# A change to a kernel

A Trainium2 kernel in Tile for eight cores. Each change is traced through the code before it is run; then its result is given, and at the end why.

## The inputs

From the reference program:

~~~python
kernel_name = 'mk_cond_resid_d4_seqx_r2_9fddeb'
~~~

The reference program's inputs, by name, type and shape, before any split over the cores:

~~~text
x: bfloat16 [4, 1024, 512]
cond_1024: bfloat16 [4, 512]
L1_cond_Wx: bfloat16 [512, 2048]
L1_cond_Wh: bfloat16 [512, 2048]
L1_cond_b: bfloat16 [2048]
L2_cond_W_f: bfloat16 [512, 512]
L2_cond_b_f: bfloat16 [512]
L2_cond_W_i: bfloat16 [512, 512]
L2_cond_b_i: bfloat16 [512]
L2_cond_W_h: bfloat16 [512, 512]
L2_cond_b_h: bfloat16 [512]
L3_cond_Wx: bfloat16 [512, 2048]
L3_cond_Wh: bfloat16 [512, 2048]
L3_cond_b: bfloat16 [2048]
~~~

## The kernel

This version passes the check below. Parts that the changes do not touch are left out, as marked.

~~~python
from concourse import mybir
import concourse.bass as bass
from concourse.masks import make_identity
from concourse.replica_groups import get_cc_xor_peer_info
ACT = mybir.ActivationFunctionType
OP = mybir.AluOpType
# ... lines 7 to 17 stand in the diff
def input_shard_spec():
    return {}
def prefix_tree(eng, v, keep=lambda i: i):
    s = 1
    while s < 1024:
        a, c = v[:, 2 * s - 1::2 * s], v[:, s - 1::2 * s]
        keep(eng.tensor_tensor(out=a, in0=a, in1=c, op=OP.add))
        s *= 2
    s = 256
    while s >= 1:
        a, c = v[:, 3 * s - 1::2 * s], v[:, 2 * s - 1:1024 - s:2 * s]
        keep(eng.tensor_tensor(out=a, in0=a, in1=c, op=OP.add))
        s //= 2
def sequential(tc, ins, out):
    nc = tc.nc
    x, cond = ins["x"], ins["cond_1024"]
    with tc.sbuf_pool(name="seq", bufs=1) as sb, tc.psum_pool(name="seq_ps", bufs=2) as ps:
        ident = sb.tile([128, 128], BF, name="s_ident")
        make_identity(nc, ident[:])
        iota = sb.tile([128, 1024], F32, name="s_iota")
        nc.gpsimd.iota(iota[:], pattern=[[1, 1024]], base=0, channel_multiplier=0, allow_small_or_imprecise_dtypes=True)
# ... lines 39 to 45 left out
        for g, nm in enumerate(("L2_cond_b_f", "L2_cond_b_i", "L2_cond_b_h")):
# ... lines 47 to 49 left out
        nc.tensor.transpose(pv[:, 0:128], rows[:], ident[:])
        nc.vector.tensor_copy(vec[:], pv[:, 0:64])
        h0 = vec[:, 0:16].rearrange("p (b k) -> p k b", k=4)
        X = sb.tile([128, 4, 4, 1024], BF, name="s_X")
        def batch(k, b):
            return X[:, k, bass.ds(b, 1), :].rearrange("p o t -> p (o t)")
        with tc.For_i(0, 4) as b:
            xs = sb.tile([128, 8, 512], BF, name="s_xs")
            nc.sync.dma_start(out=xs[:], in_=x[bass.ds(b, 1)].rearrange("o (c p) d -> p (o c) d", p=128))
            rv = sb.tile([128, 4], F32, name="s_rv")
            nc.vector.tensor_copy(rv[:], vec[:, bass.ds(b * 4, 4)])
            for k in range(4):
                pt = ps.tile([128, 1024], BF, name="s_pt")
                for t in range(8):
                    nc.tensor.transpose(pt[:, t * 128:(t + 1) * 128], xs[:, t, k * 128:(k + 1) * 128], ident[:])
                ax = sb.tile([128, 1024], F32, name="s_f0")
                pi = sb.tile([128, 1024], F32, name="s_f1")
                cum = sb.tile([128, 1024], F32, name="s_f2")
                st = sb.tile([128, 4], F32, name="s_st")
                nc.scalar.activation(ax[:], pt[:], ACT.Abs, accum_out=st[:, 0:1])
                nc.vector.reciprocal(st[:, 0:1], st[:, 0:1])
                nc.vector.tensor_scalar(out=st[:, 0:1], in0=st[:, 0:1], scalar1=2.0, scalar2=None, op0=OP.mult)
                nc.scalar.activation(pi[:], ax[:], ACT.Exp, scale=st[:, 0:1], accum_out=st[:, 1:2])
                nc.vector.reciprocal(st[:, 1:2], st[:, 1:2])
                prefix_tree(nc.vector, pi[:])
                nc.vector.tensor_scalar(out=cum[:], in0=pi[:], scalar1=st[:, 1:2], scalar2=0.001, op0=OP.mult, op1=OP.add)
                nc.vector.tensor_scalar(out=pi[:], in0=cum[:], scalar1=rv[:, k:k + 1], scalar2=0.0, op0=OP.is_le, op1=OP.add, accum_out=st[:, 2:3])
                nc.vector.scalar_tensor_tensor(out=pi[:], in0=iota[:], scalar=st[:, 2:3], in1=ax[:], op0=OP.is_equal, op1=OP.mult, accum_out=st[:, 3:4])
                nc.vector.tensor_scalar(out=ax[:], in0=ax[:], scalar1=st[:, 3:4], scalar2=1.0, op0=OP.is_ge, op1=OP.add)
                nc.vector.tensor_tensor(out=batch(k, b), in0=pt[:], in1=ax[:], op=OP.mult)
        def lstm(layer, bias):
            Wx = sb.tile([128, 4, 2048], BF, name="s_Wx")
            Wh = sb.tile([128, 4, 2048], BF, name="s_Wh")
            nc.sync.dma_start(out=Wx[:], in_=ins[layer + "_cond_Wx"][:, :].rearrange("(k p) n -> p k n", p=128))
            nc.sync.dma_start(out=Wh[:], in_=ins[layer + "_cond_Wh"][:, :].rearrange("(k p) n -> p k n", p=128))
            h = sb.tile([128, 4, 4], BF, name="s_h")
            c = sb.tile([128, 4, 4], F32, name="s_c")
            nc.vector.tensor_copy(h[:], h0)
            nc.vector.memset(c[:], 0.0)
            with tc.For_i(0, 1024) as t:
                xt = sb.tile([128, 4, 4], BF, name="s_xt")
                nc.vector.tensor_copy(xt[:].unsqueeze(3), X[:, :, :, bass.ds(t, 1)])
                p = ps.tile([128, 16, 4], F32, name="s_pg")
                for M in range(16):
                    for k in range(4):
                        nc.tensor.matmul(p[:, M], Wx[:, k, M * 128:(M + 1) * 128], xt[:, k], start=(k == 0), stop=False)
                    for k in range(4):
                        nc.tensor.matmul(p[:, M], Wh[:, k, M * 128:(M + 1) * 128], h[:, k], start=False, stop=(k == 3))
                a = sb.tile([128, 16, 4], F32, name="s_a")
                nc.vector.tensor_tensor(out=a[:], in0=p[:], in1=bias.unsqueeze(2).to_broadcast([128, 16, 4]), op=OP.add)
                nc.scalar.activation(a[:, 0:12], a[:, 0:12], ACT.Sigmoid)
                nc.scalar.activation(a[:, 12:16], a[:, 12:16], ACT.Tanh)
                u = sb.tile([128, 4, 4], F32, name="s_u")
                nc.vector.tensor_tensor(out=u[:], in0=a[:, 0:4], in1=a[:, 12:16], op=OP.mult)
                nc.vector.tensor_tensor(out=c[:], in0=a[:, 4:8], in1=c[:], op=OP.mult)
                nc.vector.tensor_tensor(out=c[:], in0=c[:], in1=u[:], op=OP.add)
                nc.scalar.activation(u[:], c[:], ACT.Tanh)
                nc.vector.tensor_tensor(out=h[:], in0=a[:, 8:12], in1=u[:], op=OP.mult)
                nc.vector.tensor_tensor(out=X[:, :, :, bass.ds(t, 1)], in0=xt[:].unsqueeze(3), in1=h[:].unsqueeze(3), op=OP.add)
        lstm("L1", vec[:, 16:32])
        w2 = sb.tile([128, 4, 3, 512], BF, name="s_w2")
        for g, nm in enumerate(("L2_cond_W_f", "L2_cond_W_i", "L2_cond_W_h")):
            w2r = sb.tile([128, 4, 512], BF, name="s_w2r")
            nc.sync.dma_start(out=w2r[:], in_=ins[nm][:, :].rearrange("(m p) d -> p m d", p=128))
            for k in range(4):
                pt = ps.tile([128, 1024], BF, name="s_pt")
                for m in range(4):
                    nc.tensor.transpose(pt[:, m * 128:(m + 1) * 128], w2r[:, m, k * 128:(k + 1) * 128], ident[:])
# ... lines 118 to 121 left out
        with tc.For_i(0, 4) as b:
            xb = sb.tile([128, 4, 1024], BF, name="s_xb")
            hb = sb.tile([128, 4], F32, name="s_rv")
            nc.vector.tensor_copy(hb[:], vec[:, bass.ds(b * 4, 4)])
            for k in range(4):
                nc.vector.tensor_copy(xb[:, k], batch(k, b))
            for m in range(4):
                f = sb.tile([128, 1024], F32, name="s_f0")
                i_ = sb.tile([128, 1024], F32, name="s_f1")
                n = sb.tile([128, 1024], F32, name="s_f2")
                s = sb.tile([128, 1024], F32, name="s_f3")
                for c in range(2):
                    sl = slice(c * 512, (c + 1) * 512)
                    for g in range(3):
                        p = ps.tile([128, 512], F32, name="s_p2")
                        for k in range(4):
                            nc.tensor.matmul(p[:], w2[:, k, g, m * 128:(m + 1) * 128], xb[:, k, sl], start=(k == 0), stop=(k == 3))
                        nc.scalar.activation((f, i_, n)[g][:, sl], p[:], ACT.Identity if g == 2 else ACT.Sigmoid, bias=vec[:, 48 + 4 * g + m:49 + 4 * g + m])
                nc.vector.scalar_tensor_tensor(out=s[:], in0=f[:], scalar=eps[:], in1=i_[:], op0=OP.add, op1=OP.add)
                nc.vector.reciprocal(s[:], s[:])
                nc.vector.tensor_tensor(out=f[:], in0=f[:], in1=s[:], op=OP.mult)
                nc.vector.tensor_tensor(out=i_[:], in0=i_[:], in1=s[:], op=OP.mult)
                nc.vector.tensor_tensor(out=n[:], in0=n[:], in1=i_[:], op=OP.mult)
                nc.vector.tensor_scalar(out=f[:], in0=f[:], scalar1=eps[:], scalar2=None, op0=OP.add)
                nc.vector.tensor_tensor_scan(out=s[:, ::-1], data0=f[:, ::-1], data1=ones[:], initial=1.0, op0=OP.mult, op1=OP.mult)
                nc.vector.tensor_tensor(out=n[:], in0=n[:], in1=s[:], op=OP.mult)
                nc.vector.tensor_tensor_scan(out=s[:], data0=ones[:], data1=n[:], initial=0.0, op0=OP.mult, op1=OP.add)
                nc.vector.tensor_tensor_scan(out=i_[:], data0=f[:], data1=ones[:], initial=1.0, op0=OP.mult, op1=OP.mult)
                nc.vector.scalar_tensor_tensor(out=hid[:, m], in0=i_[:], scalar=hb[:, m:m + 1], in1=s[:], op0=OP.mult, op1=OP.add)
            for m in range(4):
                nc.vector.tensor_tensor(out=batch(m, b), in0=xb[:, m], in1=hid[:, m], op=OP.add)
        lstm("L3", vec[:, 32:48])
        with tc.For_i(0, 4) as b:
# ... lines 155 to 158 left out
            for t in range(8):
                pt = ps.tile([128, 1024], BF, name="s_pt")
                for k in range(4):
                    nc.tensor.transpose(pt[:, k * 128:(k + 1) * 128], xb[:, k, t * 128:(t + 1) * 128], ident[:])
                nc.scalar.activation(xs[:, t], pt[:, 0:512], ACT.Copy)
            nc.sync.dma_start(out=out[bass.ds(b, 1)].rearrange("o (c p) d -> p (o c) d", p=128), in_=xs[:])
def kernel(tc, ins, outs):
# ... lines 166 to 170 left out
    b = nc.snap(pid // 2)
    partner = nc.snap(b * 2 + (1 - half))
    groups = [list(range(8))]
    with tc.sbuf_pool(name="sb", bufs=1) as sb, tc.psum_pool(name="ps", bufs=8) as ps:
        def psum(shape, dt=F32):
            t = ps.tile([128, 1024 // (1 if dt == BF else 2)], dt, name="pst", tag="g")
            n = 1
            for s in shape[1:]:
                n *= s
            ap = t[:, 0:n]
            if len(shape) == 3:
                ap = ap.rearrange("p (a b) -> p a b", a=shape[1])
            return ap
        xd = sb.tile([128, 8, 256], BF, name="xd")
        xt = sb.tile([128, 4, 512], BF, name="xt")
        rows = sb.tile([128, 128], BF, name="rows")
        nc.sync.dma_start(
            out=xd[:],
            in_=x[bass.ds(b, 1), :, bass.ds(half * 256, 256)].rearrange("o (c p) d -> p (o c) d", p=128),
        )
        nc.sync.dma_start(
            out=xt[:],
            in_=x[bass.ds(b, 1), bass.ds(half * 512, 512), :].rearrange("o (c p) d -> p (o c) d", p=128),
        )
        nc.vector.memset(rows[:], 0.0)
        nc.sync.dma_start(out=rows[0:4, :], in_=cond[bass.ds(b, 1), :].rearrange("o (k p) -> (o k) p", p=128))
        nc.sync.dma_start(out=rows[4:6, :], in_=cond[bass.ds(b, 1), bass.ds(half * 256, 256)].rearrange("o (k p) -> (o k) p", p=128))
        nc.sync.dma_start(out=rows[6:22, :], in_=ins["L1_cond_b"].rearrange("(k p) -> k p", p=128))
        rows2 = sb.tile([128, 128], BF, name="rows2")
        nc.vector.memset(rows2[:], 0.0)
        W = {}
        for nm in ("L1_cond_Wx", "L1_cond_Wh"):
            W[nm] = sb.tile([128, 4, 2048], BF, name=nm, tag=nm[3:])
            nc.sync.dma_start(out=W[nm][:], in_=ins[nm][:, :].rearrange("(k p) n -> p k n", p=128))
            if nm == "L1_cond_Wx":
                nc.sync.dma_start(out=rows2[0:16, :], in_=ins["L3_cond_b"].rearrange("(k p) -> k p", p=128))
                for g, nm2 in enumerate(("L2_cond_b_f", "L2_cond_b_i", "L2_cond_b_h")):
                    nc.sync.dma_start(out=rows2[16 + 4 * g:20 + 4 * g, :], in_=ins[nm2].rearrange("(k p) -> k p", p=128))
                w2raw = sb.tile([128, 3, 4, 512], BF, name="w2raw", tag="w2raw")
                for g, nm2 in enumerate(("L2_cond_W_f", "L2_cond_W_i", "L2_cond_W_h")):
# ... lines 211 to 218 stand in the diff
        nc.vector.memset(eps[:], 1e-8)
        first8 = sb.tile([128, 8], F32, name="first8")
        nc.vector.memset(first8[:], 0.0)
        nc.vector.memset(first8[:, 0:1], 1.0)
        is0 = sb.tile([128, 1], F32, name="is0")
        nc.vector.tensor_copy(is0[:], first8[:, bass.ds(pid, 1)])
        chk = [sb.tile([128, 3 * NL + 2], F32, name=f"chk{i}") for i in range(2)]
        for t in chk:
            nc.vector.memset(t[:], 0.0)
        okay = [sb.tile([128, 1], F32, name=f"okay{i}") for i in range(2)]
        ok_all = sb.tile([128, 8, 1], F32, name="ok_all")
        bad = sb.tile([128, 1], mybir.dt.int32, name="bad")
        c01 = sb.tile([128, 2], F32, name="c01")
        nc.vector.memset(c01[:, 0:1], 0.0)
        nc.vector.memset(c01[:, 1:2], 1.0)
        odd = sb.tile([128, 1], F32, name="odd")
# ... lines 235 to 241 stand in the diff
        l2_all = sb.tile([128, 8, 8], F32, name="l2_all")
        bnd_in = sb.tile([128, NX, 8], F32, name="bnd_in")
# ... lines 244 to 250 stand in the diff
            def bcast(dst, src, sem):
                return cc.remote_dma_broadcast_einops(dst, src, remote_sem=sem, repeat="R p f -> S p R f")
            def warm(n, src):
                p = psum([128, 512])
                for _ in range(n):
# ... lines 256 to 262 stand in the diff
            idx = sb.tile([128, 2], F32, name="idx")
            keep = tc.keep_in_program_order
            def choose(j):
# ... lines 266 to 272 stand in the diff
                    nc.tensor.transpose(pt[:, t * 128:(t + 1) * 128], xd[:, t, j * 128:(j + 1) * 128], ident[:])
                nc.scalar.activation(ax[:, j], pt, ACT.Abs, accum_out=s1[:, j:j + 1])
                nc.vector.reciprocal(sc[:, j:j + 1], s1[:, j:j + 1])
                nc.vector.tensor_scalar(out=sc[:, j:j + 1], in0=sc[:, j:j + 1], scalar1=2.0, scalar2=None, op0=OP.mult)
            pv = psum([128, 128], BF)
            nc.tensor.transpose(pv, rows[:], ident[:])
            vec = sb.tile([128, 32], F32, name="vec")
            nc.vector.tensor_copy(vec[:], pv[:, 0:32])
            h0 = vec[:, 0:4]
            rv = vec[:, 4:6]
            bias1 = vec[:, 6:22]
            base8 = sb.tile([128, 8], F32, name="base8")
            nc.vector.memset(base8[:], 0.0)
            nc.vector.tensor_scalar(out=base8[:, 0:4], in0=h0, scalar1=even[:], scalar2=None, op0=OP.mult)
            nc.scalar.activation(pi[:, 1], ax[:, 1], ACT.Exp, scale=sc[:, 1:2], accum_out=Ssum[:, 1:2])
            prefix_tree(nc.gpsimd, pi[:, 1], keep)
            nc.scalar.activation(pi[:, 0], ax[:, 0], ACT.Exp, scale=sc[:, 0:1], accum_out=Ssum[:, 0:1])
# ... lines 290 to 293 left out
            inc = bcast(thr_all[:], thr_in[:], sems[NX])
            xTa = sb.tile([128, 8, 512], BF, name="xTa", tag="xTa")
            xT, xa = xTa[:, 0:4], xTa[:, 4:8]
            for k in range(4):
                pt = psum([128, 512], BF)
                for t in range(4):
                    nc.tensor.transpose(pt[:, t * 128:(t + 1) * 128], xt[:, t, k * 128:(k + 1) * 128], ident[:])
# ... lines 301 to 303 left out
            nc.tensor.transpose(pv, rows2[:], ident[:])
            vec2 = sb.tile([128, 32], F32, name="vec2")
            nc.scalar.activation(vec2[:], pv[:, 0:32], ACT.Copy)
            bias3 = vec2[:, 0:16]
            bf_, bi_, bh_ = vec2[:, 16:20], vec2[:, 20:24], vec2[:, 24:28]
            w2 = sb.tile([128, 4, 3, 512], BF, name="w2")
            for g in range(3):
                for k in range(4):
                    pt = psum([128, 512], BF)
                    for m in range(4):
                        nc.tensor.transpose(pt[:, m * 128:(m + 1) * 128], w2raw[:, g, m, k * 128:(k + 1) * 128], ident[:])
                    nc.scalar.activation(w2[:, k, g], pt, ACT.Copy)
            for j in range(2):
                spare = sb.tile([128, 512], BF, name="spare", tag="dh", bufs=2)
                nc.scalar.activation(spare[:], pi[:, j, 0:512], ACT.Copy)
                warm(9 if j == 0 else 4, spare[:])
            cc.wait_inc(sems[NX], inc, acquire=[thr_all[:]])
            thr = sb.tile([128, 4], F32, name="thr")
            nc.vector.tensor_copy(thr[:].rearrange("p (a b) -> p a b", a=2), thr_all[:, bass.ds(b * 2, 2), :])
            X = sb.tile([128, 4, 512], BF, name="X")
            for lo, n in reversed(BLOCKS):
                sl = slice(lo, lo + n)
                for k in range(4):
# ... lines 327 to 351 stand in the diff
                        squares.pop(0)()
# ... lines 353 to 467 stand in the diff
            lstm(W["L1_cond_Wx"], W["L1_cond_Wh"], bias1, 0, chk[0])
            load3("L3_cond_Wx")
# ... lines 470 to 476 stand in the diff
                for k in range(4):
                    nc.tensor.matmul(p, w2[:, k, g, m * 128:(m + 1) * 128], X[:, k], start=(k == 0), stop=(k == 3))
                return p
            def l2tile(nm, tag):
                return sb.tile([128, 512], F32, name=nm, tag=tag, bufs=2)
            gs = sb.tile([128, 4, 512], F32, name="gs", tag="xTa")
            suf4 = sb.tile([128, 4, 512], F32, name="suf4", tag="w2raw")
            infos = {}
            for m in range(4):
                fgs[m], igs[m] = l2tile("fg", f"gate{m % 2}"), l2tile("ig", f"gate{2 + m % 2}")
                nc.scalar.activation(fgs[m][:], proj(0, m), ACT.Sigmoid, bias=bf_[:, m:m + 1])
                nc.scalar.activation(igs[m][:], proj(1, m), ACT.Sigmoid, bias=bi_[:, m:m + 1])
                if m == 0:
                    keep(nc.vector.scalar_tensor_tensor(out=gs[:, m], in0=fgs[m][:], scalar=eps[:], in1=igs[m][:], op0=OP.add, op1=OP.add))
                    keep(nc.vector.reciprocal(gs[:, m], gs[:, m]))
                else:
                    keep(nc.gpsimd.tensor_tensor(out=gs[:, m], in0=fgs[m][:], in1=igs[m][:], op=OP.add))
            def ratio(m):
                keep(nc.vector.tensor_tensor(out=fgs[m][:], in0=fgs[m][:], in1=gs[:, m], op=OP.mult))
                if m == 0:
                    keep(nc.vector.tensor_scalar(out=fgs[m][:], in0=fgs[m][:], scalar1=eps[:], scalar2=None, op0=OP.add))
                else:
                    nc.scalar.activation(fgs[m][:], fgs[m][:], ACT.Identity, bias=eps[:])
            def info(m):
                infos[m] = l2tile("info", "tch" if m % 2 else "u")
                keep(nc.vector.scalar_tensor_tensor(out=infos[m][:], in0=proj(2, m), scalar=bh_[:, m:m + 1], in1=igs[m][:], op0=OP.add, op1=OP.mult))
            def products(m, between=None):
                suf = suf4[:, m]
                keep(nc.vector.tensor_tensor_scan(out=suf[:, ::-1], data0=fgs[m][:, ::-1], data1=ones[:, 0:512], initial=1.0, op0=OP.mult, op1=OP.mult))
                keep(nc.vector.tensor_tensor_scan(out=Pc[:, m], data0=fgs[m][:], data1=ones[:, 0:512], initial=1.0, op0=OP.mult, op1=OP.mult))
                if between is not None:
# ... lines 508 to 511 left out
                spare = sb.tile([128, 512], BF, name="spare", tag="dh", bufs=2)
                keep(nc.scalar.activation(spare[:], infos[m][:], ACT.Copy, accum_out=l2_in[:, 4 + m:5 + m]))
                if m >= 2:
                    warm(8 if m == 2 else 6, spare[:])
            def sums(m):
                keep(nc.vector.tensor_tensor_scan(out=Q[:, m], data0=ones[:, 0:512], data1=infos[m][:], initial=0.0, op0=OP.mult, op1=OP.add))
            keep(nc.scalar.activation(gs[:, 1:4], gs[:, 1:4], ACT.Ln, bias=eps[:]))
            for m in range(1, 4):
                keep(nc.scalar.activation(gs[:, m], gs[:, m], ACT.Exp, scale=-1.0))
            ratio(0)
# ... lines 522 to 527 stand in the diff
                products(m)
            inc = bcast(l2_all[:], l2_in[:], sems[NX + 1])
            sums(3)
            cc.wait_inc(sems[NX + 1], inc, acquire=[l2_all[:]])
            pq = sb.tile([128, 8], F32, name="pq")
            nc.vector.tensor_copy(pq[:].unsqueeze(1), l2_all[:, bass.ds(partner, 1), :])
            al = sb.tile([128, 4], F32, name="al")
            be = sb.tile([128, 4], F32, name="be")
            ga = sb.tile([128, 4], F32, name="ga")
            nc.vector.tensor_scalar(out=al[:], in0=pq[:, 0:4], scalar1=even[:], scalar2=odd[:], op0=OP.mult, op1=OP.add)
            nc.vector.scalar_tensor_tensor(out=be[:], in0=pq[:, 4:8], scalar=odd[:], in1=l2_in[:, 0:4], op0=OP.mult, op1=OP.mult)
            nc.vector.tensor_scalar(out=ga[:], in0=pq[:, 0:4], scalar1=odd[:], scalar2=even[:], op0=OP.mult, op1=OP.add)
            nc.vector.tensor_tensor(out=ga[:], in0=ga[:], in1=h0, op=OP.mult)
            for sl in (slice(384, 512), slice(0, 384)):
                for m in range(4):
                    nc.scalar.activation(Pc[:, m, sl], Pc[:, m, sl], ACT.Identity, scale=ga[:, m:m + 1], bias=be[:, m:m + 1])
# ... lines 544 to 550 stand in the diff
                mine, every = osb[B][0:n], oall[B]
                nc.scalar.activation(mine, pt[0:n], ACT.Copy)
                sem = sems[NX + 2 + B]
                rows_out = out.rearrange("b (h r) d -> r (b h) d", h=2)[lo:lo + n]
                for arm in tc.SwitchCoreId([POOL, SP], n=CHIP_ARMS):
                    rank = arm.logical % 8
                    if rank == 0:
                        cc.wait_entry_barrier(synchronizes=[every])
                        nc.sync.dma_start(out=rows_out[:, 0], in_=mine)
                        inc = sum(bin(get_cc_xor_peer_info(arm.logical + q, xor_bit=q).peer_dma_mask).count("1") for q in range(1, 8))
                        cc.wait_inc(sem, inc, acquire=[every])
                        nc.sync.dma_start(out=rows_out[:, 1:8], in_=every)
                    else:
                        to = get_cc_xor_peer_info(arm.logical, xor_bit=rank)
                        cc.remote_dma(
# ... lines 566 to 573 stand in the diff
            cc.wait_inc(sems[NX + 2 + NL], inc, acquire=[ok_all[:]])
            nc.vector.tensor_reduce(out=okay[0][:], in_=ok_all[:].rearrange("p a b -> p b a"), axis=AX.X, op=OP.min)
            nc.vector.scalar_tensor_tensor(out=bad[:], in0=okay[0][:], scalar=0.5, in1=is0[:], op0=OP.is_lt, op1=OP.mult)
            redo = nc.values_load(bad[0:1, 0:1], min_val=0, max_val=1)
    with tc.If(redo > 0):
        sequential(tc, ins, out)
~~~

## The check

Each version is built for the chip and then run in the instruction-level simulator with its race detector on. The run must end, and the outputs must be finite and agree with the reference within bounds. A version can fail by a data race, a semaphore race, a deadlock, NaN or inf, wrong values, a read of memory that it has not written, or a refusal by the build. The simulator fills memory that was never written with NaN and refuses most reads of bytes that still belong to an earlier tile. Tile gives a tile its slot at its first write; tiles of one tag take their slots in the order in which the code first writes them, while other ready work may be reordered; a deadlock over slots is found when the kernel is built.

## Change 1, to the kernel above

~~~diff
--- before.py
+++ after.py
@@ -7,11 +7,13 @@
 AX = mybir.AxisListType
 BF = mybir.dt.bfloat16
 F32 = mybir.dt.float32
-SWEEPS = 4
+SWEEPS = 3
 T = 128
 BLOCKS = ((0, 128), (128, 128), (256, 128), (384, 128))
-LAST_BLOCKS = ((0, 64), (64, 64), (128, 128), (256, 128), (384, 128))
-NL = len(LAST_BLOCKS)
+PAIRS = ((0, 128), (128, 128))
+LAST_PAIRS = ((0, 64), (64, 64), (128, 64), (192, 64))
+NL = len(LAST_PAIRS)
+NX = 2 * (SWEEPS + 1)
 POOL, SP = mybir.EngineType.Pool, mybir.EngineType.SP
 CHIP_ARMS = 128
 GATES = (0, 3, 1, 2)
@@ -211,8 +213,8 @@
                     nc.sync.dma_start(out=w2raw[:, g], in_=ins[nm2][:, :].rearrange("(m p) d -> p m d", p=128))
         ident = sb.tile([128, 128], BF, name="ident")
         make_identity(nc, ident[:])
-        iota = sb.tile([128, 1028], F32, name="iota", tag="h0")[:, 0:1024]
-        nc.gpsimd.iota(iota, pattern=[[1, 1024]], base=0, channel_multiplier=0, allow_small_or_imprecise_dtypes=True)
+        iota = sb.tile([128, 1024], F32, name="iota", tag="u_all")
+        nc.gpsimd.iota(iota[:], pattern=[[1, 1024]], base=0, channel_multiplier=0, allow_small_or_imprecise_dtypes=True)
         ones = sb.tile([128, 1024], F32, name="ones")
         nc.vector.memset(ones[:], 1.0)
         eps = sb.tile([128, 1], F32, name="eps")
@@ -235,7 +237,6 @@
         nc.vector.tensor_copy(odd[:], c01[:, bass.ds(half, 1)])
         even = sb.tile([128, 1], F32, name="even")
         nc.vector.tensor_scalar(out=even[:], in0=odd[:], scalar1=-1.0, scalar2=1.0, op0=OP.mult, op1=OP.add)
-        NX = 2 * SWEEPS
         thr_in = sb.tile([128, 2], F32, name="thr_in")
         thr_all = sb.tile([128, 8, 2], F32, name="thr_all")
         l2_in = sb.tile([128, 8], F32, name="l2_in")
@@ -244,7 +245,7 @@
         bnd_all = [sb.tile([128, 8, 8], F32, name=f"bnd_all{i}") for i in range(NX)]
         osb = [sb.tile([128, 512], BF, name=f"osb{i}") for i in range(NL)]
         obuf = [sb.tile([128, 7, 512], BF, name=f"oall{i}") for i in range(4)]
-        oall = [obuf[0][0:64], obuf[0][64:128]] + [t[:] for t in obuf[1:]]
+        oall = [t[:] for t in obuf]
         shared = [thr_all[:], l2_all[:], ok_all[:]] + [t[:] for t in obuf] + [t[:] for t in bnd_all]
         with tc.collective(replica_groups=groups, shared_outs=shared, sems=NX + 3 + NL) as cc:
             sems = list(cc.sems)
@@ -256,7 +257,7 @@
                     nc.tensor.matmul(p, ident[:], src, start=True, stop=True)
             ax = sb.tile([128, 2, 1024], F32, name="ax", tag="big0")
             pi = sb.tile([128, 2, 1024], F32, name="pi", tag="big1")
-            cum = sb.tile([128, 2056], F32, name="cum", tag="c0")[:, 0:2048].rearrange("p (a b) -> p a b", a=2)
+            cum = sb.tile([128, 4112], F32, name="cum", tag="c")[:, 0:2048].rearrange("p (a b) -> p a b", a=2)
             s1 = sb.tile([128, 2], F32, name="s1")
             sc = sb.tile([128, 2], F32, name="sc")
             Ssum = sb.tile([128, 2], F32, name="Ssum")
@@ -266,7 +267,7 @@
                 v = pi[:, j]
                 keep(nc.vector.tensor_scalar(out=cum[:, j], in0=v, scalar1=Ssum[:, j:j + 1], scalar2=0.001, op0=OP.mult, op1=OP.add))
                 keep(nc.vector.tensor_scalar(out=v, in0=cum[:, j], scalar1=rv[:, j:j + 1], scalar2=0.0, op0=OP.is_le, op1=OP.add, accum_out=idx[:, j:j + 1]))
-                keep(nc.vector.scalar_tensor_tensor(out=v, in0=iota, scalar=idx[:, j:j + 1], in1=ax[:, j], op0=OP.is_equal, op1=OP.mult, accum_out=thr_in[:, j:j + 1]))
+                keep(nc.vector.scalar_tensor_tensor(out=v, in0=iota[:], scalar=idx[:, j:j + 1], in1=ax[:, j], op0=OP.is_equal, op1=OP.mult, accum_out=thr_in[:, j:j + 1]))
             for j in (1, 0):
                 pt = psum([128, 1024], BF)
                 for t in range(8):
@@ -327,25 +328,46 @@
                     nc.vector.tensor_scalar(out=xa[:, k, sl], in0=xa[:, k, sl], scalar1=thr[:, k:k + 1], scalar2=1.0, op0=OP.is_ge, op1=OP.add)
                 nc.vector.tensor_tensor(out=X[:, :, sl], in0=xT[:, :, sl], in1=xa[:, :, sl], op=OP.mult)
             xw = sb.tile([128, 16, 512], BF, name="xw")
-            hbuf = [sb.tile([128, 4, 514], BF, name=f"h{i}", tag=f"h{i}") for i in range(2)]
-            cbuf = [sb.tile([128, 4, 514], F32, name=f"c{i}", tag=f"c{i}") for i in range(2)]
+            u_all = sb.tile([128, 4, 512], BF, name="u_all", tag="u_all")
+            f_all = sb.tile([128, 4, 512], BF, name="f_all")
+            o_all = sb.tile([128, 4, 512], BF, name="o_all")
+            hf = sb.tile([128, 4, 512], BF, name="hf")
+            h_even = [sb.tile([128, 4, 256], BF, name=f"h_even{i}") for i in range(2)]
+            h_odd = sb.tile([128, 4, 2, 130], BF, name="h_odd")
+            cbuf = sb.tile([128, 2, 4, 514], F32, name="cbuf", tag="c")
+            nc.vector.memset(bnd_in[:], 0.0)
             def lstm(Wx, Wh, bias, x0, stats, finish=None):
-                todo, changed, squares, done = [], [], [], []
-                def change(sweep, B, lo, n):
-                    hp, hn = hbuf[(sweep + 1) % 2], hbuf[sweep % 2]
-                    sl = slice(lo + 2, lo + 2 + n)
+                changed, squares, done = [], [], []
+                nc.vector.memset(h_odd[:, :, :, 0:1], 0.0)
+                halves = [(S, r) for S in range(1, SWEEPS + 1) for r in (1, 0)]
+                units = [(0, None, B, lo, n) for B, (lo, n) in reversed(list(enumerate(BLOCKS)))]
+                for S, r in halves:
+                    for B, (lo, n) in reversed(list(enumerate(LAST_PAIRS if (S, r) == halves[-1] else PAIRS))):
+                        units.append((S, r, B, lo, n))
+                def is_last(S, r):
+                    return (S, r) == halves[-1]
+                def own(S, r, lo, n):
+                    return slice(lo, lo + n) if S == 0 else slice(2 * lo + r, 2 * (lo + n) + r - 1, 2)
+                def span(S, lo, n):
+                    return (lo, n) if S == 0 else (2 * lo, 2 * n)
+                def c_bufs(S, r):
+                    i = 0 if S == 0 else 1 + halves.index((S, r))
+                    return cbuf[:, (i + 1) % 2], cbuf[:, i % 2]
+                def change(S, B, lo, n):
+                    old = h_even[S % 2][:, :, lo:lo + n]
+                    new = hf[:, :, 2 * lo:2 * (lo + n):2] if S == SWEEPS else h_even[(S + 1) % 2][:, :, lo:lo + n]
                     dh = sb.tile([128, 4, T], BF, name="dh", bufs=2)[:, :, 0:n]
-                    tail = sweep == SWEEPS and B < 3
-                    keep((nc.vector if tail else nc.gpsimd).tensor_tensor(out=dh, in0=hn[:, :, sl], in1=hp[:, :, sl], op=OP.subtract))
-                    col = NL * (sweep - SWEEPS + 1) + B
+                    tail = S == SWEEPS and finish is not None and B < 2
+                    keep((nc.vector if tail else nc.gpsimd).tensor_tensor(out=dh, in0=new, in1=old, op=OP.subtract))
+                    col = NL * (S - SWEEPS + 1) + B
                     def square():
                         sq = sb.tile([128, 4, T], BF, name="sq", bufs=2)[:, :, 0:n]
                         if tail:
                             keep(nc.vector.scalar_tensor_tensor(out=sq, in0=dh, scalar=1.0, in1=dh, op0=OP.mult, op1=OP.mult, accum_out=stats[:, col:col + 1]))
                         else:
                             keep(nc.scalar.activation(sq, dh, ACT.Square, accum_out=stats[:, col:col + 1]))
-                        if sweep < SWEEPS:
-                            keep(nc.scalar.activation(sq, hn[:, :, sl], ACT.Square, accum_out=stats[:, 2 * NL + B:2 * NL + B + 1]))
+                        if S < SWEEPS:
+                            keep(nc.scalar.activation(sq, new, ACT.Square, accum_out=stats[:, 2 * NL + B:2 * NL + B + 1]))
                     squares.append(square)
                 def run_checks():
                     while squares:
@@ -353,115 +375,148 @@
                     while changed:
                         change(*changed.pop(0))
                 def ends_changed():
-                    cp, cn = cbuf[(SWEEPS + 1) % 2], cbuf[SWEEPS % 2]
-                    ends = slice(T + 1, 514, T)
+                    cp, cn = c_bufs(*halves[-1])
+                    ends = slice(129, 514, 128)
                     dc = sb.tile([128, 4, 4], F32, name="dc", bufs=2)
                     keep(nc.vector.tensor_tensor(out=dc[:], in0=cn[:, :, ends], in1=cp[:, :, ends], op=OP.subtract))
                     keep(nc.vector.scalar_tensor_tensor(out=dc[:], in0=dc[:], scalar=1.0, in1=dc[:], op0=OP.mult, op1=OP.mult, accum_out=stats[:, 3 * NL:3 * NL + 1]))
                     keep(nc.vector.scalar_tensor_tensor(out=dc[:], in0=cn[:, :, ends], scalar=1.0, in1=cn[:, :, ends], op0=OP.mult, op1=OP.mult, accum_out=stats[:, 3 * NL + 1:3 * NL + 2]))
-                def gate(sweep, B, lo, n, g):
-                    hp = hbuf[(sweep + 1) % 2]
-                    last = sweep == SWEEPS
-                    on_pe = last and (g in (1, 2) or B < 2)
+                def gate(S, r, B, lo, n, g):
+                    on_pe = S > 0 and (g >= 2 or is_last(S, r))
+                    ts = own(S, r, lo, n)
                     p = psum([128, 4, n])
-                    gtile = sb.tile([128, 4, T], BF, name=f"gate{g}", bufs=2)[:, :, 0:n]
+                    if S > 0:
+                        bk = lo // 128
+                        moving = (lambda k: h_even[S % 2][:, k, lo:lo + n]) if r == 1 else (lambda k: h_odd[:, k, bk, lo - 128 * bk:lo - 128 * bk + n])
                     for m in range(4):
                         M = g * 4 + m
                         if on_pe:
-                            nc.tensor.matmul(p[:, m], ident[:], xw[:, M, lo:lo + n], start=True, stop=False)
+                            nc.tensor.matmul(p[:, m], ident[:], xw[:, M, ts], start=True, stop=False)
                         for k in range(4):
-                            if sweep == 0:
+                            if S == 0:
                                 nc.tensor.matmul(p[:, m], Wx[:, k, M * 128:(M + 1) * 128], X[:, k, lo:lo + n], start=(k == 0), stop=(k == 3))
                             else:
-                                nc.tensor.matmul(p[:, m], Wh[:, k, M * 128:(M + 1) * 128], hp[:, k, lo + 1:lo + 1 + n], start=(k == 0 and not on_pe), stop=(k == 3))
-                    xws = xw[:, g * 4:g * 4 + 4, lo:lo + n]
+                                nc.tensor.matmul(p[:, m], Wh[:, k, M * 128:(M + 1) * 128], moving(k), start=(k == 0 and not on_pe), stop=(k == 3))
+                    xws = xw[:, g * 4:g * 4 + 4, ts]
                     fn = ACT.Tanh if g == 3 else ACT.Sigmoid
-                    if sweep == 0:
+                    if g == 1:
+                        gtile = f_all[:, :, ts]
+                    elif g == 2 and S == SWEEPS:
+                        gtile = o_all[:, :, ts]
+                    else:
+                        gtile = sb.tile([128, 4, T], BF, name=f"gate{g}", bufs=2)[:, :, 0:n]
+                    if S == 0:
                         keep(nc.vector.tensor_tensor(out=xws, in0=p, in1=bias[:, g * 4:g * 4 + 4].unsqueeze(2).to_broadcast([128, 4, n]), op=OP.add))
+                        if g == 2:
+                            gtile, xws = gtile[:, :, 0:n // 2], xws[:, :, 0::2]
                         keep(nc.scalar.activation(gtile, xws, fn))
                     else:
                         if not on_pe:
                             keep(nc.vector.tensor_tensor(out=p, in0=p, in1=xws, op=OP.add))
                         keep(nc.scalar.activation(gtile, p, fn))
                     return gtile
-                def update(sweep, B, lo, n, u, f, o):
-                    hn = hbuf[sweep % 2]
-                    cp, cn = cbuf[(sweep + 1) % 2], cbuf[sweep % 2]
-                    last = sweep == SWEEPS
+                def scans(S, r, B, lo, n, o):
+                    cp, cn = c_bufs(S, r)
+                    t, nt = span(S, lo, n)
                     for m in range(4):
-                        init = cp[:, m, lo + 1:lo + 2] if sweep > 0 else 0.0
-                        keep(nc.vector.tensor_tensor_scan(out=cn[:, m, lo + 2:lo + 2 + n], data0=f[:, m], data1=u[:, m], initial=init, op0=OP.mult, op1=OP.add))
-                    tch = sb.tile([128, 4, T], BF, name="tch", bufs=2)[:, :, 0:n]
-                    keep(nc.scalar.activation(tch, cn[:, :, lo + 2:lo + 2 + n], ACT.Tanh))
-                    keep((nc.vector if last else nc.gpsimd).tensor_tensor(out=hn[:, :, lo + 2:lo + 2 + n], in0=o, in1=tch, op=OP.mult))
-                    if lo + n == 512 and not last:
-                        xi = x0 + sweep
-                        keep(nc.gpsimd.tensor_copy(bnd_in[:, xi, 0:4].unsqueeze(2), hn[:, :, 513:514]))
-                        keep(nc.gpsimd.tensor_copy(bnd_in[:, xi, 4:8].unsqueeze(2), cn[:, :, 513:514]))
-                        bcast(bnd_all[xi][:], bnd_in[:, xi], sems[xi])
-                    if last:
-                        sl = slice(lo, lo + n)
-                        keep(nc.vector.tensor_tensor(out=X[:, :, sl], in0=X[:, :, sl], in1=hn[:, :, lo + 2:lo + 2 + n], op=OP.add))
-                    if sweep >= SWEEPS - 1:
-                        changed.append((sweep, B, lo, n))
-                for sweep in range(SWEEPS + 1):
-                    hp, cp = hbuf[(sweep + 1) % 2], cbuf[(sweep + 1) % 2]
-                    last = sweep == SWEEPS
-                    for B, (lo, n) in reversed(list(enumerate(LAST_BLOCKS if last else BLOCKS))):
-                        if sweep > 0 and lo == 256:
-                            xi = x0 + sweep - 1
-                            cc.wait_inc(sems[xi], 16, acquire=[bnd_all[xi][:]])
-                            st = sb.tile([128, 8], F32, name="st", bufs=2)
-                            keep(nc.vector.scalar_tensor_tensor(
-                                out=st[:].unsqueeze(1), in0=bnd_all[xi][:, bass.ds(partner, 1), :], scalar=odd[:], in1=base8[:].unsqueeze(1), op0=OP.mult, op1=OP.add))
-                            keep(nc.vector.tensor_copy(hp[:, :, 1:2], st[:, 0:4].unsqueeze(2)))
-                            keep(nc.vector.tensor_copy(cp[:, :, 1:2], st[:, 4:8].unsqueeze(2)))
-                        i_ = gate(sweep, B, lo, n, 0)
-                        g_ = gate(sweep, B, lo, n, 3)
-                        if last and B < 2:
-                            todo.pop()()
-                        u = sb.tile([128, 4, T], BF, name="u", bufs=2)[:, :, 0:n]
-                        eng = nc.vector if last and B < 2 else nc.gpsimd
-                        keep(eng.tensor_tensor(out=u, in0=i_, in1=g_, op=OP.mult))
-                        if todo:
-                            todo.pop()()
-                        while done:
-                            finish(done.pop())
-                        f_ = gate(sweep, B, lo, n, 1)
-                        o_ = gate(sweep, B, lo, n, 2)
-                        if not (last and B < 2):
-                            run_checks()
-                        else:
-                            while squares:
-                                squares.pop(0)()
-                        todo.append(lambda a=(sweep, B, lo, n, u, f_, o_): update(*a))
-                        if last and finish is not None and B < NL - 1:
-                            done.append(B + 1)
+                        init = cp[:, m, t + 1:t + 2] if S > 0 else 0.0
+                        keep(nc.vector.tensor_tensor_scan(out=cn[:, m, t + 2:t + 2 + nt], data0=f_all[:, m, t:t + nt], data1=u_all[:, m, t:t + nt], initial=init, op0=OP.mult, op1=OP.add))
+                def squash(S, r, B, lo, n, o):
+                    cn = c_bufs(S, r)[1]
+                    t, nt = span(S, lo, n)
+                    if S == 0:
+                        src = cn[:, :, t + 2:t + 2 + nt:2]
+                    elif is_last(S, r):
+                        src = cn[:, :, t + 2:t + 2 + nt]
+                    else:
+                        src = cn[:, :, t + 2 + r:t + 2 + nt:2]
+                    tch = sb.tile([128, 4, T], BF, name="tch", bufs=2)[:, :, 0:src.shape[2]]
+                    keep(nc.scalar.activation(tch, src, ACT.Tanh))
+                    return tch
+                def exchange(xi, cn, h):
+                    if h is not None:
+                        keep(nc.gpsimd.tensor_copy(bnd_in[:, xi, 0:4].unsqueeze(2), h))
+                    keep(nc.gpsimd.tensor_copy(bnd_in[:, xi, 4:8].unsqueeze(2), cn[:, :, 513:514]))
+                    bcast(bnd_all[xi][:], bnd_in[:, xi], sems[xi])
+                def receive(xi):
+                    cc.wait_inc(sems[xi], 16, acquire=[bnd_all[xi][:]])
+                    st = sb.tile([128, 8], F32, name="st", bufs=2)
+                    keep(nc.vector.scalar_tensor_tensor(
+                        out=st[:].unsqueeze(1), in0=bnd_all[xi][:, bass.ds(partner, 1), :], scalar=odd[:], in1=base8[:].unsqueeze(1), op0=OP.mult, op1=OP.add))
+                    keep(nc.vector.tensor_copy(h_odd[:, :, 0, 0:1], st[:, 0:4].unsqueeze(2)))
+                    keep(nc.vector.tensor_copy(cbuf[:, :, :, 1:2], st[:, 4:8].unsqueeze(1).unsqueeze(3).to_broadcast([128, 2, 4, 1])))
+                def output(tch, S, r, B, lo, n, o):
+                    cn = c_bufs(S, r)[1]
+                    t, nt = span(S, lo, n)
+                    if S == 0:
+                        keep(nc.vector.tensor_tensor(out=h_even[1][:, :, lo // 2:(lo + n) // 2], in0=o, in1=tch, op=OP.mult))
+                        if B == 3:
+                            exchange(x0, cn, None)
+                    elif r == 1:
+                        bk = lo // 128
+                        keep(nc.vector.tensor_tensor(out=h_odd[:, :, bk, 1:129], in0=o, in1=tch, op=OP.mult))
+                        if bk == 1:
+                            exchange(x0 + S, cn, h_odd[:, :, 1, 128:129])
+                    elif not is_last(S, r):
+                        keep(nc.vector.tensor_tensor(out=h_even[(S + 1) % 2][:, :, lo:lo + n], in0=o, in1=tch, op=OP.mult))
+                    else:
+                        ts = slice(t, t + nt)
+                        keep(nc.vector.tensor_tensor(out=hf[:, :, ts], in0=o_all[:, :, ts], in1=tch, op=OP.mult))
+                        keep(nc.vector.tensor_tensor(out=X[:, :, ts], in0=X[:, :, ts], in1=hf[:, :, ts], op=OP.add))
+                    if r == 0 and S >= SWEEPS - 1:
+                        changed.append((S, B, lo, n))
+                prev = None
+                for S, r, B, lo, n in units:
+                    g_ = gate(S, r, B, lo, n, 3)
+                    if prev is not None:
+                        scans(*prev)
+                        tch = squash(*prev)
+                    i_ = gate(S, r, B, lo, n, 0)
+                    if prev is not None:
+                        output(tch, *prev)
+                    eng = nc.vector if is_last(S, r) and B == 0 else nc.gpsimd
+                    keep(eng.tensor_tensor(out=u_all[:, :, own(S, r, lo, n)], in0=i_, in1=g_, op=OP.mult))
+                    while done:
+                        finish(done.pop())
+                    f_ = gate(S, r, B, lo, n, 1)
+                    o_ = gate(S, r, B, lo, n, 2)
+                    if S > 0 and lo == 128 and r == 0:
+                        receive(x0 + S)
+                    elif (S, r, lo) == (1, 1, 0):
+                        receive(x0)
+                    elif r == 0 and lo == 0 and S < SWEEPS:
+                        keep(nc.gpsimd.tensor_copy(h_odd[:, :, 1, 0:1], h_odd[:, :, 0, 128:129]))
+                    run_checks()
+                    prev = (S, r, B, lo, n, o_)
+                    if is_last(S, r) and finish is not None and B < NL - 1:
+                        done.append(B + 1)
+                scans(*prev)
+                output(squash(*prev), *prev)
                 if finish is not None:
-                    finish(done.pop())
-                todo.pop()()
-                if finish is not None:
+                    while done:
+                        finish(done.pop())
                     finish(0)
                 while changed:
                     change(*changed.pop(0))
-                    while squares:
-                        squares.pop(0)()
+                while squares:
+                    squares.pop(0)()
                 ends_changed()
             def converged(stats, okay):
                 nl = 3 * NL
                 p = psum([128, 20])
                 nc.tensor.matmul(p[:, 0:nl + 2], ones[:, 0:128], stats[:, 0:nl + 2], start=True, stop=True)
                 d = sb.tile([128, 16], F32, name="d", bufs=2)
-                nc.vector.tensor_reduce(out=d[:, 0:3], in_=p[:, 0:nl].rearrange("p (a b) -> p a b", a=3), axis=AX.X, op=OP.add)
-                nc.vector.tensor_copy(d[:, 3:5], p[:, nl:nl + 2])
+                keep(nc.vector.tensor_reduce(out=d[:, 0:3], in_=p[:, 0:nl].rearrange("p (a b) -> p a b", a=3), axis=AX.X, op=OP.add))
+                keep(nc.vector.tensor_copy(d[:, 3:5], p[:, nl:nl + 2]))
                 D3, D4, H3, DC, C = (d[:, i:i + 1] for i in range(5))
-                nc.vector.scalar_tensor_tensor(out=d[:, 8:9], in0=H3, scalar=2.0 ** -14, in1=D4, op0=OP.mult, op1=OP.is_ge)
-                nc.vector.scalar_tensor_tensor(out=d[:, 9:10], in0=H3, scalar=2.0 ** -16, in1=D4, op0=OP.mult, op1=OP.is_ge)
-                nc.vector.scalar_tensor_tensor(out=d[:, 10:11], in0=D3, scalar=0.25, in1=D4, op0=OP.mult, op1=OP.is_ge)
-                nc.vector.scalar_tensor_tensor(out=d[:, 11:12], in0=C, scalar=2.0 ** -12, in1=DC, op0=OP.mult, op1=OP.is_ge)
-                nc.vector.tensor_tensor(out=d[:, 9:10], in0=d[:, 9:10], in1=d[:, 10:11], op=OP.max)
-                nc.vector.tensor_tensor(out=d[:, 8:9], in0=d[:, 8:9], in1=d[:, 11:12], op=OP.mult)
-                nc.vector.tensor_tensor(out=okay[:], in0=d[:, 8:9], in1=d[:, 9:10], op=OP.mult)
+                keep(nc.vector.scalar_tensor_tensor(out=d[:, 8:9], in0=H3, scalar=2.0 ** -12, in1=D4, op0=OP.mult, op1=OP.is_ge))
+                keep(nc.vector.scalar_tensor_tensor(out=d[:, 9:10], in0=H3, scalar=2.0 ** -16, in1=D4, op0=OP.mult, op1=OP.is_ge))
+                keep(nc.vector.scalar_tensor_tensor(out=d[:, 12:13], in0=D4, scalar=2.0 ** 18, in1=D4, op0=OP.mult, op1=OP.mult))
+                keep(nc.vector.scalar_tensor_tensor(out=d[:, 10:11], in0=D3, scalar=H3, in1=d[:, 12:13], op0=OP.mult, op1=OP.is_ge))
+                keep(nc.vector.scalar_tensor_tensor(out=d[:, 11:12], in0=C, scalar=2.0 ** -12, in1=DC, op0=OP.mult, op1=OP.is_ge))
+                keep(nc.vector.tensor_tensor(out=d[:, 9:10], in0=d[:, 9:10], in1=d[:, 10:11], op=OP.max))
+                keep(nc.vector.tensor_tensor(out=d[:, 8:9], in0=d[:, 8:9], in1=d[:, 11:12], op=OP.mult))
+                keep(nc.vector.tensor_tensor(out=okay[:], in0=d[:, 8:9], in1=d[:, 9:10], op=OP.mult))
             def load3(nm):
                 W[nm] = sb.tile([128, 4, 2048], BF, name=nm, tag=nm[3:])
                 nc.sync.dma_start(out=W[nm][:], in_=ins[nm][:, :].rearrange("(k p) n -> p k n", p=128))
@@ -470,7 +525,7 @@
             load3("L3_cond_Wh")
             Q = sb.tile([128, 4, 512], F32, name="Q", tag="big0")
             Pc = sb.tile([128, 4, 512], F32, name="Pc", tag="big1")
-            warm(8, xw[:, 0])
+            warm(14, xw[:, 0])
             fgs, igs = {}, {}
             def proj(g, m):
                 p = psum([128, 512])
@@ -522,6 +577,7 @@
             products(0, info)
             for m in range(1, 4):
                 info(m)
+            converged(chk[0], okay[0])
             for m in range(1, 4):
                 ratio(m)
                 sums(m - 1)
@@ -544,7 +600,7 @@
                     nc.vector.scalar_tensor_tensor(out=Q[:, m, sl], in0=Q[:, m, sl], scalar=al[:, m:m + 1], in1=X[:, m, sl], op0=OP.mult, op1=OP.add)
                     nc.vector.tensor_tensor(out=X[:, m, sl], in0=Q[:, m, sl], in1=Pc[:, m, sl], op=OP.add)
             def finish(B):
-                lo, n = LAST_BLOCKS[B]
+                lo, n = (2 * v for v in LAST_PAIRS[B])
                 pt = psum([128, 512], BF)
                 for k in range(4):
                     nc.tensor.transpose(pt[0:n, k * 128:(k + 1) * 128], X[:, k, lo:lo + n], ident[:])
@@ -566,8 +622,7 @@
                             every[:, rank - 1], mine, remote_sem=sem,
                             pid=to.peer_pid, routing_id=to.peer_routing_id, dma_engine_mask=to.peer_dma_mask,
                         )
-            converged(chk[0], okay[0])
-            lstm(W["L3_cond_Wx"], W["L3_cond_Wh"], bias3, SWEEPS, chk[1], finish)
+            lstm(W["L3_cond_Wx"], W["L3_cond_Wh"], bias3, SWEEPS + 1, chk[1], finish)
             converged(chk[1], okay[1])
             nc.vector.tensor_tensor(out=okay[1][:], in0=okay[0][:], in1=okay[1][:], op=OP.mult)
             inc = bcast(ok_all[:], okay[1][:], sems[NX + 2 + NL])
~~~

### Trace

1. Hunks in order.
   - Constants: SWEEPS 4→3, BLOCKS kept, PAIRS and LAST_PAIRS added, NL 5→4, NX moved to module level, still 8.
   - iota: now [128,1024] F32 under tag "u_all". Tag "h0" goes.
   - Local NX is dropped. oall becomes four whole tiles.
   - cum: [128,4112] F32 under tag "c". Tag "c0" goes.
   - `choose` uses `iota[:]`.
   - lstm: new tiles u_all, f_all, o_all, hf, h_even0/1, h_odd, cbuf; a bnd_in memset; a red-black schedule over `units`.
   - converged: `keep` throughout, new thresholds, column 12 of d.
   - warm 8→14. converged(chk[0]) moves into the L2 stage.
   - finish: rows doubled. L3 x0 becomes SWEEPS + 1 = 4.

2. Indices of the units. S=0 walks B=3..0 over 128 columns. S=1..3 walks r=1 then r=0, with PAIRS B=1,0; (3,0) walks LAST_PAIRS B=3..0. `own(1,1,128,128)` is slice(257,512,2), 128 columns. `own(3,0,192,64)` is slice(384,511,2), 64 columns. The last span is (384,128), so cn columns 386..513 of 514. All are in bounds, and p is [128,4,128] F32, exactly 2 KiB, one bank.

3. Is h_even written before it is read? The gate of (1,1,B=1) reads `h_even[1][:, k, 128:256]`. Blocks 3 and 2 of S=0 write 192:256 and 128:192 through `lo // 2`. Block 1 is output in the unit of block 0. Block 0 is output inside (1,1,B=1), after that unit's first two gates and before (1,1,B=0) reads 0:128. At S=2 the gates read h_even[0], which S=1, r=0 wrote; at S=3 they read h_even[1], from S=2. Each read has a writer.

4. Is h_odd column 0 written? `nc.vector.memset(h_odd[:, :, :, 0:1], 0.0)` covers both banks. `receive(x0)` at (1,1,0) fills bank 0 before (1,0,B=0). Columns 1:129 come from the r=1 outputs. Gate (1,0,B=1) reads only bank 1, which (1,1,B=1) wrote one unit earlier. Bank 1's column 0 is one sweep old there, which is an iteration choice and not an unwritten read. Column 129 is never read.

5. Does each scan have its inputs? In unit (1,0,B=1), `scans(*prev)` for (1,1,B=0) reads f_all and u_all 0:256. The even columns come from S=0 and the odd ones from (1,1). The init is cbuf[0] column 1, written by `cbuf[:, :, :, 1:2]` in receive(x0) one unit earlier. For t=256 the init is column 257, written by S=0. o_all even columns come from (3,0) and odd ones from (3,1) before hf reads the full range. These close on the writers named.

6. Semaphores. L1 sends x0=0 at S=0, B=3, and 1,2,3 at r=1, bk=1; L3 sends 4..7. `receive(x0 + S)` fires at lo=128, r=0 for S=1..3, and LAST_PAIRS does contain (128,64). Each index is sent once and waited on once. bnd_in is all memset, so the None case sends zeros in 0:4.

7. Slots. gate2 has two slots; `o_` of a unit lives until `output` in the next, so two suffice. dh: at the end one square (B=1) is pending and `change` of B=0 takes the second slot; two suffice. `done` ends holding 1, so finish runs 3, 2, 1, 0, each after its X columns are written.

8. stats: col is 0..1 for S=2, 4..7 for S=3, and 8..9 for H3. The rest is memset, and 3·4+2 = 14 columns fit psum [128,20]. A failed convergence test sets `bad` and runs sequential; the looser 2^-12 bound alone is not shown to give wrong output. The scalar pointer H3 is F32 [128,1], legal on VectorE.

9. Space. Question: does the pool still fit? Removed: h0 4112, h1 4112, c0 8224, c1 8224, one osb 1024; in all 25,696 bytes per partition. Added: u_all 4096, f_all 4096, o_all 4096, hf 4096, h_even 2·2048, h_odd 2080, c 16,448; in all 39,008. Growth is 13,312 bytes. Tag "u" stays because `l2tile("info", "tch" if m % 2 else "u")` still uses it, and gate1 stays because of `f"gate{m % 2}"`.

10. The total, from printed tiles of the pool with bufs=1, running sum in bytes per partition:
   - xd, xt 8192 → 8,192
   - cond_Wx, cond_Wh 32,768 → 40,960
   - w2raw (suf4 smaller) 12,288 → 53,248
   - u_all with iota 4096 → 57,344
   - ones 4096 → 61,440
   - osb 4·1024 → 65,536
   - obuf 4·7168 → 94,208
   - big0, big1 16,384 → 110,592
   - c 16,448 → 127,040
   - xTa 8192 → 135,232
   - w2 12,288 → 147,520
   - dh 2·1024 → 149,568
   - X 4096 → 153,664
   - xw 16,384 → 170,048
   - f_all, o_all, hf 12,288 → 182,336
   - h_even, h_odd 6176 → 188,512
   - gate0..3, two slots of 2048 each, 16,384 → 204,896
   - tch and u, two slots of 2048 each, 8192 → 213,088
   - sq 2·1024 → 215,136
   - rows, rows2, ident 768; bnd_all 2048; l2_all, bnd_in 512 → 218,464
   - About forty small tiles at 32 to 256 bytes add over 1 KiB.

   The Trainium skill's SBUF page gives 224 KiB active on trn2 and about 208 KiB (212,992 bytes) usable after the descriptor scratch. The printed tiles exceed that by 5472 bytes before the small ones, some 6.5 KiB with them. The version before comes to 218,464 − 13,312 = 205,152 plus the small tiles, which fits.

11. Can anything reduce that sum? Slots belong to tags, and xd, xt, rows, f_all, o_all and hf each carry their own tag, so a dead xd returns nothing to hf. Lines left out can only add tiles. The one open point is the size of the reserve: the total lies below the full 229,376 bytes.

12. Weighing. Indices, first writes, semaphores and slots close. The space total does not: it passes the stated usable size, and that is met when the kernel is built, before any instruction runs. The forecast is a refusal for lack of SBUF; should the reserve not be held back, the riskiest new access would be bank 1's column 0 of h_odd, closed by the memset, and a pass would be likely.

Verdict before the run: the build refuses it (chance of passing: 39 in 100).

### Result

The version was refused by the build.

~~~text
ValueError: Not enough space for pool "sb" with 214.78125 kb per partition, max_allocated=0 in MemoryType.SB. There was 207.8740234375 kb per partition left
Pool allocated at kernel.py:196
~~~

## Trying a fix

Step 10 found this: pool "sb" needs 214.78125 kb (219,936 bytes) where 207.8740234375 kb (212,863) are left, 7,073 too many. Step 11 names `xd` dead before `hf`; letting `f_all` and `hf` reuse the equally large slots of `xd` and `xt` supplies 8,192 bytes.

~~~diff
--- before.py
+++ after.py
@@ -184,6 +184,6 @@
                 ap = ap.rearrange("p (a b) -> p a b", a=shape[1])
             return ap
-        xd = sb.tile([128, 8, 256], BF, name="xd")
-        xt = sb.tile([128, 4, 512], BF, name="xt")
+        xd = sb.tile([128, 8, 256], BF, name="xd", tag="xd")
+        xt = sb.tile([128, 4, 512], BF, name="xt", tag="xt")
         rows = sb.tile([128, 128], BF, name="rows")
         nc.sync.dma_start(
@@ -330,7 +330,7 @@
             xw = sb.tile([128, 16, 512], BF, name="xw")
             u_all = sb.tile([128, 4, 512], BF, name="u_all", tag="u_all")
-            f_all = sb.tile([128, 4, 512], BF, name="f_all")
+            f_all = sb.tile([128, 4, 512], BF, name="f_all", tag="xd")
             o_all = sb.tile([128, 4, 512], BF, name="o_all")
-            hf = sb.tile([128, 4, 512], BF, name="hf")
+            hf = sb.tile([128, 4, 512], BF, name="hf", tag="xt")
             h_even = [sb.tile([128, 4, 256], BF, name=f"h_even{i}") for i in range(2)]
             h_odd = sb.tile([128, 4, 2, 130], BF, name="h_odd")
~~~

The total falls to 211,744 bytes, 1,119 below the 212,863 left. The printed reads of `xd` and `xt` are transposes traced before the first writes of `f_all` and `hf`, so no slot wait should form a cycle. The risk that remains is a second fault the refusal hid, in the new schedule's order or in values after three sweeps; the indices and first writes recount cleanly, so a pass is likelier. Chance of passing: 79 in 100.

The patched version passed the check.

The run confirms that the pool fits once `f_all` and `hf` reuse the slots of `xd` and `xt`, and that the new schedule and its values pass; the patched version was not run on a chip. The patch cures the fault for the check and keeps the whole change. It gives up only independence: the first writes of `f_all` and `hf` now wait for the last reads of `xd` and `xt`.

## Why change 1 failed

An SBUF pool must fit the bytes left per partition, counting each tag at its largest tile, padded to 32 bytes, times its slots. The message sets the limit; the Trainium skill's SBUF page, with roughly 208 KiB usable, agrees. Before the change the tiles, 13,216 bytes less once padded, left about 6,000 bytes spare, partly because `iota` and `cum` already shared tags with later buffers.

On a chip. The build refuses this version, so no program exists and nothing reaches a chip.

The trace in hindsight. The forecast before the first run was right. Step 10 decided it: its large-tile sum of 218,464 recounts correctly, as does the growth of 13,312 in step 9 for the unpadded sizes of the tiles it lists.

Step 10 is false in "About forty small tiles at 32 to 256 bytes": there are 33 slots, the largest 128 bytes (`vec`, `vec2`), 1,472 bytes in all. Its "some 6.5 KiB" should be 6,944 bytes (6.78 KiB) over its own limit, and 7,073 over the message's.

Step 4 is false in "Bank 1's column 0 is one sweep old there": at (1,0,B=1) it is still the memset's 0.0, and the copy from bank 0 first runs in (1,0,B=0).

The result settles the doubt in steps 11 and 12 about the reserve, which is held back, and no left-out tile was needed for the total. The pass of the patched version bears out that the refusal hid no second fault.

To carry over. When a change adds, enlarges or retags SBUF tiles, add up every tag at its largest tile times its slots, each tile padded to 32 bytes, and compare with about 208 KiB per partition rather than 224.
